# A change to a kernel

A Trainium2 kernel in raw Bass. Each change is traced through the code before it is run; then its result is given, and at the end why.

## The inputs

From the reference program:

~~~python
kernel_name = 'mk_adaln_ffn_d2_seqx_r8_e472f6'
~~~

The reference program's inputs, by name, type and shape:

~~~text
x: float32 [32, 128, 128]
cond_1024: float32 [32, 128]
L0_cond_gate_w: float32 [384, 4]
L0_cond_gate_b: float32 [4]
L0_cond_time_w: float32 [128, 8]
L0_cond_time_b: float32 [8]
L0_cond_ew1: float32 [4, 128, 512]
L0_cond_eb1: float32 [4, 512]
L0_cond_ew2: float32 [4, 512, 128]
L0_cond_eb2: float32 [4, 128]
L0_cond_sw1: float32 [128, 512]
L0_cond_sb1: float32 [512]
L0_cond_sw2: float32 [512, 128]
L0_cond_sb2: float32 [128]
L0_ffn_w_router: float32 [128, 8]
L0_ffn_w_gating: float32 [128, 8]
L0_ffn_w_gate: float32 [8, 128, 512]
L0_ffn_w_up: float32 [8, 128, 512]
L0_ffn_w_down: float32 [8, 512, 128]
L1_cond_W_router: float32 [8, 256]
L1_cond_router_bias: float32 [8]
L1_cond_s_w1: float32 [2, 256, 128]
L1_cond_s_w3: float32 [2, 256, 128]
L1_cond_s_w2: float32 [2, 128, 256]
L1_cond_r_w1: float32 [8, 128, 128]
L1_cond_r_w2: float32 [8, 128, 128]
L1_ffn_U1: float32 [128, 32]
L1_ffn_V1: float32 [32, 512]
L1_ffn_b1: float32 [512]
L1_ffn_U2: float32 [512, 32]
L1_ffn_V2: float32 [32, 128]
L1_ffn_b2: float32 [128]
~~~

## The kernel

This version passes the check below. Parts that the changes do not touch are left out, as marked.

~~~python
from contextlib import ExitStack
import concourse.bass as bass
from concourse import mybir
ALU = mybir.AluOpType
ACT = mybir.ActivationFunctionType
F32 = mybir.dt.float32
F32R = mybir.dt.float32r
AX = mybir.AxisListType.X
P = 128
NB = 32
NT = NB * P
BLK = 512
NBLK = NT // BLK
SEG = (0, 42, 86, 128)
LATE = NBLK - 3
LAG = 5
NH = LAG + 1
NS = 4
NG = 3
NZ = 4
NO = 2
WARM = 2
# ... lines 23 to 30 stand in the diff
SMALL = _at
SOON = SM["m2"][1]
AW = 1024
BW = 1536
UP = 2048
# ... lines 36 to 43 stand in the diff
NR = 3
LOW = slice(64, 96)
# ... lines 46 to 52 stand in the diff
        self.sem, self.at = sem, {}
    def add(self, key):
        self.at[key] = len(self.at) + 1
    def of(self, key):
        return self.sem, self.at[key]
def plan():
    items = []
    for blk in range(FRONT):
# ... lines 61 to 63 left out
    for blk in range(FRONT, NBLK):
        items += [Item("A", blk, 0, f, f == 3) for f in range(4)]
    for ex in range(8):
        for blk in range(NBLK):
# ... lines 68 to 83 left out
def bc(ap, axis, shape):
    return ap.unsqueeze(axis).to_broadcast(shape)
def build(nc, x_d, small_d, pack_d, wa_d, wb_d, wc_d, wf_d, scr_d, wup_d, wdown_d, out_d):
    with ExitStack() as ctx:
        def sb(name, shape, dt=F32, c=None):
            return (c or ctx).enter_context(nc.sbuf_tensor(name, shape, dt))
        def sem(name):
            return ctx.enter_context(nc.semaphore(name))
# ... lines 92 to 98 stand in the diff
        ST = sb("ST", [P, 2, BW])
        CWB = sb("CWB", [P, 2, 4 * BLK])
        HH = sb("HH", [P, NH, BLK], F32R)
        HL = sb("HL", [P, NH, BLK], F32R)
        TMP = sb("TMP", [P, 2, BLK])
# ... lines 104 to 109 left out
        small4 = sb("small4", [P, 16, 4])
        pairs = sb("pairs", [P, 2, 4, NPAIR])
        WP = sb("WP", [P, NPAIR])
        index = sb("index", [P, NGRP, 9], mybir.dt.int32)
        sc = sb("sc", [P, NB])
        q0 = sb("q0", [P, 256])
        q1 = sb("q1", [P, 128])
        q2 = sb("q2", [P, 256])
        q3 = sb("q3", [P, 256])
        q4 = sb("q4", [P, 128])
        r0 = sb("r0", [P, 32])
# ... lines 121 to 127 stand in the diff
        GWD = sb("GWD", [P, NR, DROW], F32R, actx)
        WM = sb("WM", [P, 2, BLK], F32, actx)
        actx.close()
        Hf = sb("Hf", [P, NS, BLK])
        FOLD = sb("FOLD", [P, 12, 32])
        WBH1 = sb("WBH1", [P, BW], F32R)
        WBL1 = sb("WBL1", [P, BW], F32R)
# ... lines 135 to 143 stand in the diff
        QS = sb("QS", [P, BLK], F32R)
        ps = [ctx.enter_context(nc.psum_tensor(f"ps{i}", [P, BLK], F32)) for i in range(8)]
        WBH, WBL = [WBH0, WBH1], [WBL0, WBL1]
        zb, ob, ab = ps[0:NZ], ps[NZ:NZ + NO], ps[NZ + NO:8]
        def S(name):
            return sm[:, SM[name][0]:SM[name][1]]
# ... lines 150 to 152 left out
        f_x = [sem(f"f_x{i}") for i in range(NBLK)]
        f_sm, f_sm2, f_pack = sem("f_sm"), sem("f_sm2"), sem("f_pack")
# ... lines 155 to 160 left out
        f_gx, f_gu, f_gd = [[sem(f"{n}{i}") for i in range(NR)] for n in ("f_gx", "f_gu", "f_gd")]
# ... lines 162 to 165 left out
        s_z = sem("s_z")
        s_down = sem("s_down")
        s_small = sem("s_small")
        s_act = sem("s_act")
        s_prod = sem("s_prod")
        s_gated = sem("s_gated")
        s_hi_act, s_hi_dve = sem("s_hi_act"), sem("s_hi_dve")
        s_lo_dve, s_lo_pool = sem("s_lo_dve"), sem("s_lo_pool")
        s_wa_hi, s_wa_lo, s_wa0_lo = sem("s_wa_hi"), sem("s_wa_lo"), sem("s_wa0_lo")
        s_w_hi, s_w_lo, s_u2 = sem("s_w_hi"), sem("s_w_lo"), sem("s_u2")
# ... lines 176 to 181 stand in the diff
        s_chain, s_gp, s_ein, s_exp, s_q4, s_tanh = [sem(n) for n in ("s_chain", "s_gp", "s_ein", "s_exp", "s_q4",
                                                                      "s_tanh")]
        s_gw, s_wr = sem("s_gw"), sem("s_wr")
        s_seg, s_sel, s_pairs, s_index, s_wm = [sem(n) for n in ("s_seg", "s_sel", "s_pairs", "s_index", "s_wm")]
        items = plan()
        slots = len(items) + LAG + 20
        for k, it in enumerate(items):
# ... lines 189 to 191 left out
        for n, it in enumerate(real):
            it.n = n
        pos = {(it.kind, it.blk, it.ex, it.f): it for it in real}
        downs = {}
        for it in real:
# ... lines 197 to 206 left out
        def when(times, after=0):
# ... lines 208 to 237 left out
        first_load = 19
# ... lines 239 to 245 stand in the diff
        fill_b |= {first_b[ex - 1] + 2: ex for ex in range(2, 8)}
# ... lines 247 to 253 left out
        for it in real:
# ... lines 255 to 268 left out
        for it in real:
# ... lines 270 to 290 left out
        def hidden(it):
            if it.kind in "AGF":
# ... lines 293 to 299 stand in the diff
                return s_gated, n_gated[it.n]
            if it.inplace:
# ... lines 302 to 311 left out
        for it in real:
            if it.kind != "F":
                key = (it.kind, it.blk, it.ex) if it.kind in "AGB" else ("C", it.blk)
# ... lines 315 to 319 left out
        def o_free(u):
            return (s_fin, u + 1) if u < n_units_ab else (s_ps, u - n_units_ab + 1)
        t_of = {}
        for it in real:
# ... lines 324 to 330 stand in the diff
        small = Order(s_small)
# ... lines 332 to 421 left out
        def ph_free(key):
            before = [k for k, v in ph.at.items() if v == ph.at[key] - 1]
# ... lines 424 to 433 left out
        for key in st_fills[1]:
            st_count[key] += 1
        def st_split(key):
            if key[0] == "B":
# ... lines 438 to 444 stand in the diff
            for ex in range(8):
                free = pos["R", b - 1, ex, 0].k if b else done("B", 4 * (ex // 4) + 3, 7, 3)
                gate_slots.setdefault(max(scr_slots["B", b // 4], free) + 1, []).append((b, ex))
        def gate_place(ex):
# ... lines 449 to 457 stand in the diff
                wh, wl = expert_weights(0 if it.kind == "A" else it.blk % NR + 1, 0)
# ... lines 459 to 478 left out
        def result_bias(g):
            return GWD[:, g % NR, 1024:1025].bitcast(F32)
        def result_mask(g):
            return GWD[:, g % NR, 1025:DROW].bitcast(F32)
# ... lines 483 to 487 left out
        def sync_program(e):
# ... lines 489 to 501 left out
            for k in range(slots):
# ... lines 503 to 524 left out
                for i, h in spilled.get(k, []):
                    d = wdown_d if h else wup_d
                    w = (GWD if h else GWU)[:, (i - 1) % NR, 0:1024]
# ... lines 528 to 536 stand in the diff
                    e.wait_ge(s_index, 1)
                    found = []
                    for g in range(NR):
                        found.append(sources(g))
# ... lines 541 to 551 stand in the diff
                if k in load_d:
                    g = load_d[k]
                    e.wait_ge(s_fin, pos["G", g - NR, 0, 3].u + 1)
                    load_down(e, g, found[g])
                if k in fill_b:
                    ex = fill_b[k]
                    slot = ex % 2
# ... lines 559 to 574 left out
                if k in fill_c:
                    i = fill_c[k]
                    slot = i % 2
# ... lines 578 to 589 left out
                if LAG <= k < len(items) + LAG and items[k - LAG]:
                    it = items[k - LAG]
                    if it.kind == "B" and it.last and it.blk % 4 == 3 and it.ex < 7:
                        g = it.blk // 4
                        e.wait_ge(s_fin, it.u + 1)
                        src = scr_d[0, g].rearrange("(e t) k -> e (t k)", e=8)[it.ex + 1].partition_broadcast(P)
                        e.dma_start(CWB[:, g, :], src).then_inc(f_cw[g], 16)
            for b in range(NBLK):
# ... lines 598 to 619 stand in the diff
                mm = e.matmul(ps[NZ - 1][:, :], AC[:, 4 * FRONT, :], block_sums(FRONT), start=i == 0, stop=i == WARM - 1)
            mm.then_inc(s_warm, 1)
            for k in range(slots):
                if k == g_in:
                    bk = ab_bank("gl")
# ... lines 625 to 632 left out
                if k == g_sort:
                    bk = ab_bank("t")
# ... lines 635 to 639 left out
                if k == g_table:
                    bk = ab_bank("t")
                    e.wait_ge(s_pairs, 1)
                    for x in range(4):
                        mm = e.matmul(bk[:, 264:264 + NPAIR], S("sample")[0:NB, :], pairs[0:NB, 0, x, :], start=x == 0,
                                      stop=x == 3)
                    mm.then_inc(s_small, 1)
# ... lines 647 to 653 stand in the diff
                                      start=x == 0, stop=x == 3)
                    mm.then_inc(s_small, 1)
                if k == text + 2:
                    e.wait_ge(*ab_free("text"))
                    e.wait_ge(s_gp, 2)
                    e.matmul(ab_bank("text")[:, 0:256], S("ones"), q0[:, 0:256], start=True, stop=True).then_inc(
                        s_small, 1)
                if k in route_a:
                    for b in route_a[k]:
                        bk = ab_bank(("A", "half", b // 4))
# ... lines 664 to 675 left out
                if k in route_b:
                    b = route_b[k]
                    bk = ab_bank(("B", b))
# ... lines 679 to 692 left out
                if k == fold:
                    bk = ab_bank("fold")
# ... lines 695 to 701 left out
                if k in last_mm:
                    b = last_mm[k]
                    bk = ab_bank(("y", b))
# ... lines 705 to 711 left out
        def up(e, it):
            for j, z in enumerate(it.z):
                if z >= NZ:
                    e.wait_ge(*z_free(z - NZ))
                elif z == NZ - 1:
                    e.wait_ge(s_warm, 1)
                if it.kind == "F":
                    if it.f == 0:
                        e.wait_ge(s_ps, it.blk + 1)
# ... lines 721 to 735 stand in the diff
                if it.kind == "S" and it.blk == 0 and fresh:
                    e.wait_ge(*w_hi.of("v2"))
                    e.wait_ge(s_u2, 4)
                if fresh and it.kind == "A":
                    if it.blk < NBLK - 2:
                        e.wait_ge(s_x_hi, it.blk + 1)
# ... lines 742 to 753 left out
                if fresh and it.kind == "A":
                    if it.blk == 0:
                        e.wait_ge(s_x_lo0, 1)
                    elif it.blk < NBLK - 2:
# ... lines 758 to 763 stand in the diff
                    e.wait_ge(s_b_lo, it.blk + 1)
                e.matmul(o, wh, tokens(it, 1), start=False, stop=True).then_inc(s_z, 1)
        def down(e, it):
            hs, n = it.n % NH, it.cols
            if it.kind in "SRF":
                bk = q_bank(it.blk) if it.kind == "F" else ob[it.u % NO]
# ... lines 770 to 782 left out
            bk = ob[it.u % NO]
# ... lines 784 to 801 left out
        def scalar_program(e):
# ... lines 803 to 813 left out
            for k in range(slots):
                if k == g_exp:
                    e.wait_ge(s_ein, 1)
                    e.activation(small4[0:NB, 5, :], small4[0:NB, 4, :], ACT.Exp).then_inc(s_exp, 1)
# ... lines 818 to 824 stand in the diff
                    u = q2[:, 0:256].rearrange("p (t c e) -> p t c e", c=2, e=8)
# ... lines 826 to 840 left out
                if k in low_rank:
                    b = low_rank[k]
                    e.wait_ge(s_down, pos["R", b, 7, 0].n + 1)
                    if ph_free(("P", b)):
                        e.wait_ge(*ph_free(("P", b)))
                    e.activation(PH[:, :], ob[pos["R", b, 7, 0].u % NO][:, :], ACT.Copy).then_inc(s_ph, 1)
                if k in read_q:
                    b = read_q[k]
# ... lines 849 to 854 stand in the diff
                    e.wait_ge(s_z, z + 1)
                    if it.kind in "AGF":
                        if not it.inplace:
                            e.wait_ge(*lo[it.n - NS])
                        if it.kind == "F":
                            bias = col("b1", it.f)
                        elif it.kind == "A":
                            bias = col("sb1", it.f)
# ... lines 863 to 869 stand in the diff
                    else:
                        if sg_free(it):
                            e.wait_ge(*sg_free(it))
                        e.activation(Sg[:, it.n % NG, :], zb[z % NZ][:, :], ACT.Silu).then_inc(s_act, 1)
                if 1 <= k <= len(items) and items[k - 1] and items[k - 1].hi_act:
                    it = items[k - 1]
                    e.wait_ge(*hidden(it))
                    if it.n >= NH:
                        e.wait_ge(s_down, it.n - NH + 1)
                    e.activation(HH[:, it.n % NH, 0:it.cols], hidden_place(it), ACT.Copy).then_inc(s_hi_act, 1)
                for it in read.get(k, ()):
                    if it.kind == "A" and it.blk < FRONT:
# ... lines 882 to 889 stand in the diff
                n_chain[0] += 1
                i.then_inc(s_chain, 1)
            def after():
                e.wait_ge(s_chain, n_chain[0])
            def gates(k):
                bk, bj = ab_bank("gl"), ab_bank("t")
# ... lines 896 to 904 stand in the diff
                    xv = XT[:, :, :].rearrange("p k n -> p (k n)").rearrange("p (b t) -> p b t", t=P)
                    if i == 0:
                        for b in range(4 * h, 4 * h + 4):
                            e.wait_ge(f_x[b], 16)
# ... lines 909 to 918 left out
                    e.scalar_tensor_tensor(out=sc[:, :], in0=sc[:, :], scalar=1.0, in1=S("cond"), op0=ALU.add,
                                           op1=ALU.mult).then_inc(s_gp, 1)
                if k == text:
                    e.tensor_tensor(q0[:, 0:256].rearrange("p (b e) -> p b e", e=8), bc(S("cond"), 2, [P, NB, 8]),
                                    bc(S("wrt"), 1, [P, NB, 8]), ALU.mult).then_inc(s_gp, 1)
# ... lines 924 to 949 left out
                if k == g_top:
# ... lines 951 to 960 left out
                    link(e.tensor_reduce(one(6), rank2, AX, ALU.max))
                    after()
# ... lines 963 to 987 stand in the diff
                    after()
                    e.tensor_tensor(pairs[0:NB, 0, :, :], bc(S("slot")[0:NB, :], 1, shape), bc(key, 2, shape),
                                    ALU.is_equal).then_inc(s_pairs, 1)
# ... lines 991 to 1007 left out
                if k == g_gate + 1:
                    shape = [NB, 4, NPAIR]
                    after()
                    e.wait_ge(s_pairs, 1)
# ... lines 1012 to 1047 stand in the diff
                u = q2[:, 0:256].rearrange("p (t c e) -> p t c e", c=2, e=8)
                w = q3[:, 0:256].rearrange("p (t c e) -> p t c e", c=2, e=8)
# ... lines 1050 to 1083 left out
                    e.tensor_copy(q3[:, 0:P], ab_bank(("A", "turn", g))[:, 0:P]).then_inc(s_ab, 1)
            def choose(g, k):
                s3 = [P, 16, 8]
                s, sel, rk = pick_place(g)
                hot = q1[:, 0:128].rearrange("p (t e) -> p t e", e=8)
# ... lines 1089 to 1147 left out
            def finish(it):
                bk = ob[it.u % NO]
                e.wait_ge(s_down, it.n + 1)
                if it.kind == "A":
                    e.wait_ge(*acc_done(NGRP - 1))
                    e.scalar_tensor_tensor(out=block_sums(it.blk), in0=bk[:, :], scalar=col("sb2"),
                                           in1=block_sums(it.blk), op0=ALU.add, op1=ALU.add).then_inc(s_fin, 1)
                    return
                t = t_of[it.kind, it.blk, it.ex]
# ... lines 1157 to 1168 stand in the diff
                    if g == 0 and it.ex == 0:
                        e.wait_ge(f_first[it.blk], 16)
                    elif it.blk % 4 == 0:
# ... lines 1172 to 1185 stand in the diff
                    b = split_a[k]
                    e.wait_ge(s_a_hi, b + 1)
                    e.tensor_tensor(XL[:, b, :], block_sums(b), XH[:, b, :].bitcast(F32), ALU.subtract).then_inc(
# ... lines 1189 to 1192 left out
                    e.tensor_copy(LR[:, 16 * g:16 * g + 16, :], ab_bank(("A", "half", g))[:, 0:256].rearrange(
                        "p (t e) -> p t e", e=16)).then_inc(s_ab, 1)
# ... lines 1195 to 1252 left out
                    e.scalar_tensor_tensor(out=PS[:, b % 2, :], in0=PH[:, :].bitcast(F32), scalar=col("m2"),
                                           in1=ob[pos["R", b, 7, 0].u % NO][:, :], op0=ALU.mult,
                                           op1=ALU.add).then_inc(s_ps, 1)
# ... lines 1256 to 1260 left out
                    e.scalar_tensor_tensor(out=QS[:, :], in0=PH[:, :].bitcast(F32), scalar=col("m2"),
                                           in1=q_bank(b)[:, :], op0=ALU.mult, op1=ALU.add).then_inc(s_ab, 1)
# ... lines 1263 to 1277 left out
                if k < len(items) and items[k] and items[k].kind == "R":
# ... lines 1279 to 1281 left out
                    e.wait_ge(*lo[it.n - NS])
                    e.tensor_tensor(Hf[:, it.n % NS, :], zb[it.z[0] % NZ][:, :], gate_place(it.ex),
# ... lines 1284 to 1290 stand in the diff
                            e.wait_ge(s_down, it.n - NH + 1)
                        e.tensor_copy(h, f).then_inc(s_hi_dve, 1)
                    if not it.lo_pool:
                        e.wait_ge(*hi[it.n])
                        e.tensor_tensor(l, f, h.bitcast(F32), ALU.subtract).then_inc(s_lo_dve, 1)
# ... lines 1296 to 1298 left out
        def gpsimd_program(e):
            e.memset(AC[:, 4 * FRONT:4 * FRONT + 4, :], 0.0).then_inc(s_zero, 1)
            e.memset(AC[:, 4 * FRONT + 4:NB + 4, :], 0.0).then_inc(s_zero, 1)
            e.wait_ge(s_wa_hi, 2)
# ... lines 1303 to 1309 stand in the diff
                    c = slice(h * 512, h * 512 + 512)
                    wh, wl = expert_weights(i, h)
                    e.wait_ge(f_st[1] if i == 1 else f_wa[i], 16)
                    if i > NR:
                        e.wait_ge(f_wex[i - NR - 1], 32)
                    e.tensor_copy(wh, stage_a[i][:, c]).then_inc(s_wa_hi, 1)
                    e.wait_ge(s_wa_hi, 2 * i + h + 1)
# ... lines 1317 to 1326 stand in the diff
                    e.wait_ge(*w_hi.of(("B", ex, j)))
                    e.tensor_tensor(WBL[ex % 2][:, c], ST[:, ex % 2, c], WBH[ex % 2][:, c].bitcast(F32),
                                    ALU.subtract).then_inc(s_w_lo, 1)
# ... lines 1330 to 1343 left out
                if k == folded + 1:
# ... lines 1345 to 1349 left out
                    e.tensor_tensor(WD[:, :, 3, :], FOLD[:, :, :], WD[:, :, 0, :].bitcast(F32),
# ... lines 1351 to 1365 stand in the diff
                    e.tensor_tensor(HL[:, it.n % NH, :], Hf[:, it.n % NS, :], HH[:, it.n % NH, :].bitcast(F32),
                                    ALU.subtract).then_inc(s_lo_pool, 1)
                for it in read.get(k, ()):
                    if it.kind == "G":
                        t = t_of["G", it.blk, 0]
# ... lines 1371 to 1377 stand in the diff
                        t = t_of["B", it.blk, it.ex]
                        e.wait_ge(s_fin, it.u + 1)
                        e.wait_ge(*acc_done(t - 1))
                        e.tensor_tensor(XT[:, it.blk, :], XT[:, it.blk, :], TMP[:, t % 2, :], ALU.add).then_inc(
# ... lines 1382 to 1384 left out
        def _(e):
            sync_program(e)
        @block.tensor
        def _(e):
            tensor_program(e)
        @block.scalar
        def _(e):
            scalar_program(e)
        @block.vector
        def _(e):
            vector_program(e)
        @block.gpsimd
        def _(e):
            gpsimd_program(e)
def kernel(**inputs):
# ... lines 1400 to 1407 left out
    def cols(v):
        return v.reshape(-1, P).T
    def every(v):
        return np.broadcast_to(v.reshape(1, -1), (P, v.size))
    x = a["x"][:, perm, :].reshape(NT, P).T
    part = np.arange(P)[:, None] // 32
    wr = a["L1_cond_W_router"]
    small = {
        "gw": rows(a["L0_cond_gate_w"]), "tw": a["L0_cond_time_w"], "wrx": wr[:, :P].T, "wrt": wr[:, P:].T,
        "rw": np.concatenate([a["L0_ffn_w_router"], a["L0_ffn_w_gating"]], 1),
        "gb": every(a["L0_cond_gate_b"]), "tb": every(a["L0_cond_time_b"]), "rb": every(a["L1_cond_router_bias"]),
# ... lines 1419 to 1426 stand in the diff
        "ident": np.eye(P, dtype=f32), "ones": np.ones((P, P), f32),
    }
    small = np.concatenate([small[n] for n in SM], 1)
# ... lines 1430 to 1462 left out
~~~

## The check

Each version is built for the chip and then run in the instruction-level simulator with its race detector on. The run must end, and the outputs must be finite and agree with the reference within bounds. A version can fail by a data race, a semaphore race, a deadlock, NaN or inf, wrong values, a read of memory that it has not written, or a refusal by the build. The simulator fills memory that was never written with NaN and refuses most reads of bytes that still belong to an earlier tile. The race detector takes semaphore waits and drains, with what follows from them, as order. Queue order serves between TensorE's matmuls and transposes, except in the row-tile case below; on another engine it does not order a compute instruction's write after an earlier compute instruction's read, whatever the distance. It also counts as data races, when nothing orders them, two engines on one PSUM bank and 32-partition quadrant, reads included; two matmuls from different row tiles of one tiling mode into one bank and quadrant; and two Pool instructions in which different Q7 cores both read or both write the same 16 partitions, the cores being counted from each operand's start partition. A wait on an engine's compute instruction covers its earlier compute instructions. Most reads of SBUF or PSUM bytes last written under another tensor's name are refused, padding included.

## Change 1, to the kernel above

~~~diff
--- before.py
+++ after.py
@@ -23,8 +23,8 @@
 SM = {}
 _at = 0
 for _name, _n in [("gw", 12), ("tw", 8), ("wrx", 8), ("wrt", 8), ("rw", 16), ("gb", 4), ("tb", 8), ("rb", 8),
-                  ("sb1", 4), ("sb2", 1), ("b1", 4), ("b2", 1), ("cond", 32), ("desc8", 8), ("four", 32),
-                  ("tri4", 16), ("group", 19), ("m2", 1), ("slot", 76), ("tri32", 32), ("sample", 128),
+                  ("sb1", 4), ("sb2", 1), ("b1", 4), ("b2", 1), ("cond", 32), ("desc8", 8),
+                  ("group", 13), ("m2", 1), ("slot", 68), ("upto", 160), ("tri32", 32), ("sample", 128),
                   ("ident", 128), ("ones", 128)]:
     SM[_name] = (_at, _at + _n)
     _at += _n
@@ -36,8 +36,14 @@
 DN = 1536
 FW = 1184
 BIG = 3e38
-NGRP = 19
-NPAIR = 4 * NGRP
+FULL, HALVES = 13, 8
+NGRP = FULL + HALVES
+NPAIR = 4 * FULL + 2 * HALVES
+def group_order():
+    full = [(4 * i, 4, i) for i in range(FULL)]
+    half = [(4 * FULL + 2 * i, 2, FULL + i) for i in range(HALVES)]
+    return [(full if c == "F" else half).pop(0) for c in "FFFHFHFFHFHFFHFHFHFFH"]
+GROUPS = group_order()
 FRONT = 6
 UROW = 1024 + 4
 DROW = 1024 + 1 + P
@@ -46,7 +52,7 @@
 class Item:
     def __init__(self, kind, blk, ex, f, last):
         self.kind, self.blk, self.ex, self.f, self.last = kind, blk, ex, f, last
-        self.cols = BLK
+        self.cols = GROUPS[blk][1] * P if kind == "G" else BLK
         self.inplace = kind in "AG" or (kind == "F" and blk >= LATE and f % 2 == 1)
 class Order:
     def __init__(self, sem):
@@ -92,7 +98,7 @@
         XT = sb("XT", [P, NBLK, BLK])
         XHL = sb("XHL", [P, NBLK, 2, BLK], F32R)
         XH, XL = XHL[:, :, 0, :], XHL[:, :, 1, :]
-        XS = XHL[:, :, :, :].rearrange("p b a (s t) -> p (b a s t)", t=P).rearrange("p (s a t) -> p s a t", a=2, t=P)
+        XSAMPLE = XT[:, :, :].rearrange("p b n -> p (b n)").rearrange("p (s t) -> p s t", t=P)
         sm = sb("sm", [P, SMALL])
         WBH0 = sb("WBH0", [P, BW], F32R)
         WBL0 = sb("WBL0", [P, BW], F32R)
@@ -121,7 +127,8 @@
         r1 = sb("r1", [P, 32])
         r2 = sb("r2", [P, 32])
         actx = ctx.enter_context(ExitStack())
-        GX = sb("GX", [P, NR, 4, 2, P], F32R, actx)
+        GX = sb("GX", [P, NR, BLK], F32, actx)
+        GHL = sb("GHL", [P, 2, 2, BLK], F32R, actx)
         AC = sb("AC", [P, NB + 4, P], F32, actx)
         WAS = sb("WAS", [P, 2, 2, 512], F32R, actx)
         GWU = sb("GWU", [P, NR, UROW], F32R, actx)
@@ -135,9 +142,9 @@
         WCH = sb("WCH", [P, UP], F32R)
         WCL = sb("WCL", [P, UP], F32R)
         V2S = sb("V2S", [P, P], F32R)
+        V1S = sb("V1S", [P, BLK], F32R)
         Sg = sb("Sg", [P, NG, BLK])
         WD = sb("WD", [P, 12, 4, 32], F32R)
-        V1S = sb("V1S", [P, BLK], F32R)
         U2S = sb("U2S", [P, 4, 4, 32], F32R)
         PH = sb("PH", [P, BLK], F32R)
         PS = sb("PS", [P, 2, BLK], F32R)
@@ -176,6 +183,7 @@
         s_fold, s_wd = sem("s_fold"), sem("s_wd")
         s_x_hi, s_x_lo0, s_x_lo, s_x_end = sem("s_x_hi"), sem("s_x_lo0"), sem("s_x_lo"), sem("s_x_end")
         s_a_hi, s_a_lo = sem("s_a_hi"), sem("s_a_lo")
+        s_g_hi, s_g_lo = sem("s_g_hi"), sem("s_g_lo")
         s_b_hi, s_b_lo = sem("s_b_hi"), sem("s_b_lo")
         s_fin, s_acc = sem("s_fin"), sem("s_acc")
         s_ab, s_ph, s_ps = sem("s_ab"), sem("s_ph"), sem("s_ps")
@@ -239,7 +247,9 @@
         split_x = {0: (2, 3), 7: (4,), 15: (5,)}
         g_in, g_best, g_top, g_exp, g_sort, g_key, g_pairs = 9, 10, 11, 12, 13, 14, 15
         g_table, g_gate, g_index, g_gates, g_weight = 17, 16, 18, 20, 21
-        split_end = {8: 6, 12: 7}
+        split_end = {pos["G", 2, 0, 0].k: (6, 0), pos["G", 2, 0, 2].k: (6, 1), pos["G", 6, 0, 0].k: (7, 0),
+                     pos["G", 6, 0, 2].k: (7, 1)}
+        split_g = {pos["G", g - 1, 0, 1].k if g else pos["G", 0, 0, 0].k - 1: g for g in range(NGRP)}
         first_b = [pos["B", 0, ex, 0].k for ex in range(8)]
         text = first_b[2]
         fill_b = {pos["G", 8, 0, 0].k: 0, first_b[0] + LAG + 10: 1}
@@ -293,7 +303,7 @@
                 return s_act, it.n + 1
             return (s_gated, n_gated[it.n]) if it.kind == "R" else (s_prod, n_prod[it.n])
         def hidden_place(it):
-            return zb[it.z[0] % NZ][:, :] if it.inplace else Hf[:, it.n % NS, :]
+            return zb[it.z[0] % NZ][:, 0:it.cols] if it.inplace else Hf[:, it.n % NS, :]
         def z_free(z):
             it, j = z_users[z]
             if it.kind == "R":
@@ -324,7 +334,7 @@
             if it.kind in "GB" and it.last:
                 t_of[it.kind, it.blk, it.ex] = len(t_of)
         def acc_done(t):
-            return s_acc, 4 * (t + 1) if t < NGRP else 3 * NGRP + t + 1
+            return s_acc, sum(GROUPS[g][1] for g in range(min(t + 1, NGRP))) + max(0, t + 1 - NGRP)
         def acc_a(b):
             return acc_done(NGRP - 1) if b < FRONT else (s_fin, pos["A", b, 0, 3].u + 1)
         ab_of, ab_done = {}, Order(s_ab)
@@ -438,7 +448,8 @@
                 return w_lo.of(("B", key[1], 2))
             return [w_lo.of(("C", 0, 512)), w_lo.of(("C", 1, 512)), small.of("fold"), w_hi.of("v2")][key[1]]
         last_a = pos["A", NBLK - 1, 0, 3].n + 1
-        load_x = {pos["G", g - NR, 0, 3].k + 1: g for g in range(NR, NGRP)}
+        load_x = {pos["G", g - NR, 0, 1].k: g for g in range(NR, NGRP)}
+        load_u = {pos["G", g - NR, 0, 3].k + 1: g for g in range(NR, NGRP)}
         load_d = {pos["G", g - NR, 0, 3].k + LAG + 1: g for g in range(NR, NGRP)}
         gate_slots = {}
         for b in range(NBLK):
@@ -449,9 +460,9 @@
             return CWB[:, ex // 4, (ex % 4) * BLK:(ex % 4) * BLK + BLK]
         stage_a = [ST[:, 0, 0:AW], ST[:, 1, 0:AW], CWB[:, 0, 0:AW], CWB[:, 0, AW:2 * AW], CWB[:, 1, 0:AW]]
         def tokens(it, part):
-            if it.kind == "G":
-                return GX[:, it.blk % NR, :, part, :]
-            return XS[:, 4 * it.blk:4 * it.blk + 4, part, :] if it.kind == "A" else XHL[:, it.blk, part, :]
+            return GHL[:, it.blk % 2, part, 0:it.cols] if it.kind == "G" else XHL[:, it.blk, part, :]
+        def tokens_loaded(g):
+            return f_gx[g % NR], 16 * sum(GROUPS[i][1] for i in range(g % NR, g + 1, NR))
         def up_weights(it, j):
             if it.kind in "AG":
                 a = it.f * P
@@ -528,9 +539,8 @@
                     e.wait_ge(s_wa_lo, 2 * i + h)
                     e.dma_start(d[i - 1, :, 0:1024], w.bitcast(F32)).then_inc(f_wex[i - 1], 16)
                 if k == first_load:
-                    e.wait_ge(s_x_hi, NBLK - 2)
-                    e.wait_ge(s_x_lo, NBLK - 3)
-                    e.wait_ge(s_x_end, 4)
+                    for b in range(NBLK):
+                        e.wait_ge(f_x[b], 16)
                     for i in range(4):
                         e.wait_ge(f_wex[i], 32)
                     e.wait_ge(f_pack, 32)
@@ -541,11 +551,15 @@
                         load_up(e, g, found[g])
                         load_tokens(e, g, found[g])
                         load_down(e, g, found[g])
+                    e.wait_ge(s_index, 2)
                     found.append(sources(NR))
                 if k in load_x:
                     g = load_x[k]
+                    e.wait_ge(s_g_lo, g - NR + 1)
+                    load_tokens(e, g, found[g])
+                if k in load_u:
+                    g = load_u[k]
                     e.wait_ge(s_act, pos["G", g - NR, 0, 3].n + 1)
-                    load_tokens(e, g, found[g])
                     load_up(e, g, found[g])
                     if g + 1 < NGRP:
                         found.append(sources(g + 1))
@@ -598,22 +612,21 @@
                 e.wait_ge(f_out[b], 16)
         def indices(engine, g, a, b, most):
             _, v = nc.values_load_multi_w_load_instructions(
-                index[0:1, g, a:b], engines=(engine,), min_val=0, max_val=most,
+                index[0:1, GROUPS[g][2], a:b], engines=(engine,), min_val=0, max_val=most,
                 skip_runtime_bounds_check_because="the table counts 32 samples and 4 experts and is clamped")
             return v
         def sources(g):
-            return indices(mybir.EngineType.SP, g, 0, 4, NB - 1) + indices(mybir.EngineType.SP, g, 4, 5, 3)
+            return indices(mybir.EngineType.SP, g, 0, GROUPS[g][1], NB - 1) + indices(mybir.EngineType.SP, g, 4, 5, 3)
         def load_tokens(e, g, v):
-            for j in range(4):
-                e.dma_start(GX[:, g % NR, j, :, :].bitcast(F32).rearrange("p a t -> p (a t)"),
-                            XS[:, bass.ds(v[j], 1), :, :].bitcast(F32).rearrange("p s a t -> p (s a t)")).then_inc(
-                                f_gx[g % NR], 16)
+            for j in range(GROUPS[g][1]):
+                e.dma_start(GX[:, g % NR, j * P:j * P + P],
+                            XSAMPLE[:, bass.ds(v[j], 1), :].rearrange("p s t -> p (s t)")).then_inc(f_gx[g % NR], 16)
         def load_up(e, g, v):
             e.dma_start(GWU[:, g % NR, :].bitcast(F32),
-                        wup_d[bass.ds(v[4], 1)].rearrange("x p n -> (x p) n")).then_inc(f_gu[g % NR], 16)
+                        wup_d[bass.ds(v[-1], 1)].rearrange("x p n -> (x p) n")).then_inc(f_gu[g % NR], 16)
         def load_down(e, g, v):
             e.dma_start(GWD[:, g % NR, :].bitcast(F32),
-                        wdown_d[bass.ds(v[4], 1)].rearrange("x p n -> (x p) n")).then_inc(f_gd[g % NR], 16)
+                        wdown_d[bass.ds(v[-1], 1)].rearrange("x p n -> (x p) n")).then_inc(f_gd[g % NR], 16)
         def tensor_program(e):
             e.wait_ge(s_zero, 1)
             for i in range(WARM):
@@ -647,7 +660,7 @@
                 if k == g_gates:
                     bk = ab_bank("t")
                     e.wait_ge(*small.of("table"))
-                    e.wait_ge(s_index, 1)
+                    e.wait_ge(s_index, 2)
                     e.wait_ge(s_pairs, 2)
                     for x in range(4):
                         mm = e.matmul(bk[:, 264 + NPAIR:264 + 2 * NPAIR], S("ones")[0:NB, :], pairs[0:NB, 1, x, :],
@@ -721,15 +734,13 @@
                     e.matmul(zb[z % NZ][:, :], V1S[:, it.f * P:it.f * P + P], PS[:, it.blk % 2, :], start=True,
                              stop=True).then_inc(s_z, 1)
                     continue
-                o = zb[z % NZ][:, :]
-                if it.kind in "AG":
-                    o = o.rearrange("p (s t) -> p s t", t=P)
+                o = zb[z % NZ][:, 0:it.cols]
                 wh, wl = up_weights(it, j)
                 fresh = it.f == 0 and j == 0 and it.ex == 0
                 if it.kind == "A" and it.blk == 0 and it.f == 0:
                     e.wait_ge(s_wa_hi, 1)
                 if it.kind == "G" and it.f == 0:
-                    e.wait_ge(f_gx[it.blk % NR], 64 * (it.blk // NR + 1))
+                    e.wait_ge(s_g_hi, it.blk + 1)
                     e.wait_ge(f_gu[it.blk % NR], 16 * (it.blk // NR + 1))
                 if it.kind == "B" and it.blk == 0 and it.f == 0:
                     e.wait_ge(*w_hi.of(("B", it.ex, j)))
@@ -758,6 +769,8 @@
                         e.wait_ge(s_x_lo, it.blk)
                     else:
                         e.wait_ge(s_x_end, 2 * it.blk - 10)
+                if fresh and it.kind == "G":
+                    e.wait_ge(s_g_lo, it.blk + 1)
                 if fresh and it.kind == "B":
                     e.wait_ge(s_a_lo, it.blk + 1)
                 if fresh and it.kind == "S":
@@ -818,7 +831,7 @@
                 if k in split_a:
                     b = split_a[k]
                     e.wait_ge(*acc_a(b))
-                    e.wait_ge(s_z, pos["G", NGRP - 1, 0, 3].z[0] + 1 if b < FRONT else pos["A", b, 0, 3].z[0] + 1)
+                    e.wait_ge(s_z, pos["A", b, 0, 3].z[0] + 1)
                     e.activation(XH[:, b, :], block_sums(b), ACT.Copy).then_inc(s_a_hi, 1)
                 if k in exp_a:
                     g = exp_a[k]
@@ -849,6 +862,13 @@
                     e.wait_ge(s_down, pos["F", b, 0, 3].n + 1)
                     e.wait_ge(*ph_free(("Q", b)))
                     e.activation(PH[:, :], q_bank(b)[:, :], ACT.Copy).then_inc(s_ph, 1)
+                if k in split_g:
+                    g = split_g[k]
+                    c = slice(0, GROUPS[g][1] * P)
+                    e.wait_ge(*tokens_loaded(g))
+                    if g >= 2:
+                        e.wait_ge(s_z, pos["G", g - 2, 0, 3].z[0] + 1)
+                    e.activation(GHL[:, g % 2, 0, c], GX[:, g % NR, c], ACT.Copy).then_inc(s_g_hi, 1)
                 if k < len(items) and items[k]:
                     it = items[k]
                     z = it.z[0]
@@ -863,7 +883,7 @@
                         else:
                             bias = biases(it.blk)[:, it.f:it.f + 1]
                             e.wait_ge(f_gu[it.blk % NR], 16 * (it.blk // NR + 1))
-                        e.activation(hidden_place(it), zb[z % NZ][:, :], ACT.Gelu_apprx_tanh,
+                        e.activation(hidden_place(it), zb[z % NZ][:, 0:it.cols], ACT.Gelu_apprx_tanh,
                                      bias=bias).then_inc(s_act, 1)
                     elif it.kind == "R":
                         e.activation(zb[z % NZ][:, :], zb[z % NZ][:, :], ACT.Gelu).then_inc(s_act, 1)
@@ -882,8 +902,6 @@
                         e.wait_ge(s_down, it.n + 1)
                         e.activation(block_sums(it.blk), ob[it.u % NO][:, :], ACT.Identity,
                                      bias=col("sb2")).then_inc(s_fin, 1)
-        def xs(b):
-            return XT[:, b, :].rearrange("p (s t) -> p s t", t=P)
         def vector_program(e):
             n_chain = [0]
             def link(i):
@@ -896,9 +914,12 @@
                 v = lambda i: bk[0:NB, 4 * i:4 * i + 4]
                 u = lambda i: small4[0:NB, i, :]
                 one = lambda i: small4[0:NB, 8 + i // 4, i % 4:i % 4 + 1]
-                mod, hot, sel, nq, first, wgt, key = small4[0:NB, 0:2, :], u(2), u(3), u(6), u(7), v(22), v(23)
+                mod, hot, sel, wgt, key = small4[0:NB, 0:2, :], u(2), u(3), v(22), v(23)
                 logit, scaled, shifted, prob, rank1, rest, rank2, both = [v(i) for i in (4, 5, 6, 10, 11, 12, 13, 14)]
                 diff, ex = u(4), u(5)
+                spare4 = small4[0:NB, 11:16, :].rearrange("p a b -> p (a b)")
+                fours, twos, full, most, room, at4 = [spare4[:, a:b] for a, b in ((0, 5), (5, 10), (10, 14), (14, 18))] + [
+                    u(6), u(7)]
                 desc = S("desc8")[0:NB, 4:8]
                 if 2 <= k <= 7:
                     h, i = (k - 2) // 3, (k - 2) % 3
@@ -963,25 +984,45 @@
                     e.scalar_tensor_tensor(out=sel, in0=rank2, scalar=one(6), in1=hot, op0=ALU.is_equal,
                                            op1=ALU.add).then_inc(s_sel, 1)
                 if k == g_key:
-                    more = pairs[0:NB, 0, 0, 0:32].rearrange("p (e j) -> p e j", j=8)
-                    upto = bk[0:NB, 64:80].rearrange("p (e j) -> p e j", j=4)
+                    shape = [NB, 5, 4, 8]
+                    more = pairs[0:NB, 0, :, :].rearrange("p x s -> p (x s)")[:, 0:160].rearrange(
+                        "p (a e j) -> p a e j", a=5, e=4)
+                    upto = S("upto")[0:NB, :].rearrange("p (a e j) -> p a e j", a=5, e=4)
+                    count, rank = bj[0:NB, 260:264], bj[0:NB, 256:260]
+                    odd, left, low, at2, end = [v(i) for i in (24, 25, 26, 27, 28)]
+                    def before(out, number):
+                        wide = bc(bc(number, 1, [NB, 5, 4]), 3, shape)
+                        link(e.tensor_tensor(more, wide, upto, ALU.is_gt))
+                        after()
+                        link(e.tensor_reduce(out, more.rearrange("p a e j -> p a (e j)"), AX, ALU.add))
+                        after()
+                    e.wait_ge(f_sm2, 16)
                     e.wait_ge(*small.of("sort"))
-                    link(e.tensor_tensor(more, bc(bj[0:NB, 260:264], 2, [NB, 4, 8]),
-                                         S("four")[0:NB, :].rearrange("p (e j) -> p e j", j=8), ALU.is_gt))
-                    after()
-                    link(e.tensor_reduce(nq, more, AX, ALU.add))
-                    after()
-                    link(e.tensor_tensor(upto, S("tri4")[0:NB, :].rearrange("p (e j) -> p e j", j=4),
-                                         bc(nq, 1, [NB, 4, 4]), ALU.mult))
-                    after()
-                    link(e.tensor_reduce(v(20), upto, AX, ALU.add))
-                    after()
-                    link(e.tensor_tensor(first, v(20), nq, ALU.subtract))
-                    after()
-                    link(e.scalar_tensor_tensor(out=v(21), in0=first, scalar=4.0, in1=bj[0:NB, 256:260], op0=ALU.mult,
+                    before(fours, count)
+                    link(e.tensor_tensor(full, fours[:, 1:5], fours[:, 0:4], ALU.subtract))
+                    link(e.tensor_scalar(room, fours[:, 0:4], -1.0, float(FULL), ALU.mult, ALU.add))
+                    link(e.tensor_scalar(odd, count, 2.0, 3.0, ALU.mult, ALU.add))
+                    after()
+                    link(e.scalar_tensor_tensor(out=most, in0=room, scalar=0.0, in1=full, op0=ALU.max, op1=ALU.min))
+                    link(e.scalar_tensor_tensor(out=at4, in0=fours[:, 0:4], scalar=4.0, in1=rank, op0=ALU.mult,
                                                 op1=ALU.add))
                     after()
-                    link(e.tensor_tensor(key, v(21), sel, ALU.mult))
+                    link(e.scalar_tensor_tensor(out=left, in0=most, scalar=-8.0, in1=odd, op0=ALU.mult, op1=ALU.add))
+                    link(e.scalar_tensor_tensor(out=end, in0=most, scalar=4.0, in1=rank, op0=ALU.mult, op1=ALU.is_ge))
+                    link(e.scalar_tensor_tensor(out=low, in0=most, scalar=-4.0, in1=rank, op0=ALU.mult, op1=ALU.add))
+                    after()
+                    before(twos, left)
+                    link(e.scalar_tensor_tensor(out=at2, in0=twos[:, 0:4], scalar=2.0, in1=low, op0=ALU.mult, op1=ALU.add))
+                    after()
+                    link(e.scalar_tensor_tensor(out=at4, in0=at4, scalar=float(4 * FULL), in1=at2, op0=ALU.subtract,
+                                                op1=ALU.subtract))
+                    after()
+                    link(e.tensor_tensor(at4, at4, end, ALU.mult))
+                    after()
+                    link(e.scalar_tensor_tensor(out=key, in0=at2, scalar=float(4 * FULL), in1=at4, op0=ALU.add,
+                                                op1=ALU.add))
+                    after()
+                    link(e.tensor_tensor(key, key, sel, ALU.mult))
                 if k == g_pairs:
                     shape = [NB, 4, NPAIR]
                     e.wait_ge(f_sm2, 16)
@@ -1012,36 +1053,40 @@
                     e.tensor_tensor(pairs[0:NB, 1, :, :], pairs[0:NB, 0, :, :], bc(wgt, 2, shape),
                                     ALU.mult).then_inc(s_pairs, 1)
                 if k == g_gate + 1:
-                    shape = [1, NGRP, 4]
                     past = q1[0:1, 0:4 * NGRP].rearrange("p (g e) -> p g e", e=4)
-                    link(e.tensor_tensor(past, bc(bk[0:1, 80:84], 1, shape), bc(S("group")[0:1, :], 2, shape),
-                                         ALU.is_le))
+                    for a, n, upto in ((0, FULL, fours), (FULL, HALVES, twos)):
+                        shape = [1, n, 4]
+                        link(e.tensor_tensor(past[:, a:a + n, :], bc(upto[0:1, 1:5], 1, shape),
+                                             bc(S("group")[0:1, 0:n], 2, shape), ALU.is_le))
                     after()
                     link(e.tensor_reduce(q1[0:1, 100:100 + NGRP], past, AX, ALU.add))
                     after()
                     link(e.tensor_scalar(index[0:1, :, 4], q1[0:1, 100:100 + NGRP], 3.0, None, ALU.min))
                 if k == g_index:
-                    table = bj[0:1, 264:264 + NPAIR].rearrange("p (g s) -> p g s", s=4)
                     e.wait_ge(*small.of("table"))
-                    after()
-                    link(e.tensor_scalar(index[0:1, :, 0:4], table, float(NB), float(NB - 1), ALU.add, ALU.min))
-                    after()
-                    spare = q1[0:1, 0:NPAIR].rearrange("p (g s) -> p g s", s=4)
-                    link(e.scalar_tensor_tensor(out=spare, in0=table, scalar=0.0, in1=bc(S("group")[0:1, 0:4], 1, [1, NGRP, 4]),
-                                                op0=ALU.is_equal, op1=ALU.mult))
-                    after()
-                    e.scalar_tensor_tensor(out=index[0:1, :, 5:9], in0=table, scalar=float(NB), in1=spare, op0=ALU.add,
-                                           op1=ALU.add).then_inc(s_index, 1)
+                    for a, n, m, r in ((0, FULL, 4, 0), (4 * FULL, HALVES, 2, FULL)):
+                        table = bj[0:1, 264 + a:264 + a + n * m].rearrange("p (g s) -> p g s", s=m)
+                        after()
+                        link(e.tensor_scalar(index[0:1, r:r + n, 0:m], table, float(NB), float(NB - 1), ALU.add, ALU.min))
+                        spare = q1[0:1, a:a + n * m].rearrange("p (g s) -> p g s", s=m)
+                        link(e.scalar_tensor_tensor(out=spare, in0=table, scalar=0.0,
+                                                    in1=bc(S("group")[0:1, 0:m], 1, [1, n, m]), op0=ALU.is_equal,
+                                                    op1=ALU.mult))
+                        after()
+                        e.scalar_tensor_tensor(out=index[0:1, r:r + n, 5:5 + m], in0=table, scalar=float(NB), in1=spare,
+                                               op0=ALU.add, op1=ALU.add).then_inc(s_index, 1)
                 if k == g_weight:
                     e.wait_ge(*small.of("gates"))
                     e.tensor_copy(WP[:, :], bj[:, 264 + NPAIR:264 + 2 * NPAIR]).then_inc(s_ab, 1)
                 if k in split_end:
-                    b = split_end[k]
-                    e.wait_ge(f_x[b], 16)
-                    e.tensor_copy(XS[:, 4 * b:4 * b + 4, 0, :], xs(b)).then_inc(s_x_end, 1)
-                    e.wait_ge(s_x_end, 2 * b - 11)
-                    e.tensor_tensor(XS[:, 4 * b:4 * b + 4, 1, :], xs(b), XS[:, 4 * b:4 * b + 4, 0, :].bitcast(F32),
-                                    ALU.subtract).then_inc(s_x_end, 1)
+                    b, part = split_end[k]
+                    if part == 0:
+                        e.wait_ge(f_x[b], 16)
+                        e.tensor_copy(XH[:, b, :], XT[:, b, :]).then_inc(s_x_end, 1)
+                    else:
+                        e.wait_ge(s_x_end, 2 * b - 11)
+                        e.tensor_tensor(XL[:, b, :], XT[:, b, :], XH[:, b, :].bitcast(F32), ALU.subtract).then_inc(
+                            s_x_end, 1)
             def soft(g, k):
                 v = LR[:, 16 * g:16 * g + 16, :].rearrange("p t (c e) -> p t c e", c=2)
                 s4 = [P, 16, 2, 8]
@@ -1157,12 +1202,13 @@
                 if t >= 2:
                     e.wait_ge(*acc_done(t - 2))
                 if it.kind == "G":
+                    n = it.cols
                     if it.blk == 0:
                         e.wait_ge(s_fin, FRONT)
                     e.wait_ge(f_gd[it.blk % NR], 16 * (it.blk // NR + 1))
                     e.wait_ge(s_wm, it.blk + 1)
-                    e.scalar_tensor_tensor(out=TMP[:, t % 2, :], in0=bk[:, :], scalar=result_bias(it.blk),
-                                           in1=WM[:, it.blk % 2, :], op0=ALU.add, op1=ALU.mult).then_inc(s_fin, 1)
+                    e.scalar_tensor_tensor(out=TMP[:, t % 2, 0:n], in0=bk[:, 0:n], scalar=result_bias(it.blk),
+                                           in1=WM[:, it.blk % 2, 0:n], op0=ALU.add, op1=ALU.mult).then_inc(s_fin, 1)
                 else:
                     g = it.blk // 4
                     q = CWB[:, g, (it.blk % 4) * BLK:(it.blk % 4) * BLK + BLK]
@@ -1172,14 +1218,14 @@
                         e.wait_ge(f_cw[g], 16 * (it.ex + g))
                     e.tensor_tensor(TMP[:, t % 2, :], bk[:, :], q, ALU.mult).then_inc(s_fin, 1)
             e.wait_ge(f_x[0], 16)
-            e.tensor_copy(XS[:, 0:4, 0, :], xs(0)).then_inc(s_x_hi, 1)
+            e.tensor_copy(XH[:, 0, :], XT[:, 0, :]).then_inc(s_x_hi, 1)
             e.wait_ge(s_x_hi, 1)
-            e.tensor_tensor(XS[:, 0:4, 1, :], xs(0), XS[:, 0:4, 0, :].bitcast(F32), ALU.subtract).then_inc(s_x_lo0, 1)
+            e.tensor_tensor(XL[:, 0, :], XT[:, 0, :], XH[:, 0, :].bitcast(F32), ALU.subtract).then_inc(s_x_lo0, 1)
             e.wait_ge(s_wa_hi, 1)
             wh, wl = expert_weights(0, 0)
             e.tensor_tensor(wl, stage_a[0][:, 0:512], wh.bitcast(F32), ALU.subtract).then_inc(s_wa0_lo, 1)
             e.wait_ge(f_x[1], 16)
-            e.tensor_copy(XS[:, 4:8, 0, :], xs(1)).then_inc(s_x_hi, 1)
+            e.tensor_copy(XH[:, 1, :], XT[:, 1, :]).then_inc(s_x_hi, 1)
             for k in range(slots):
                 gates(k)
                 if k in split_a:
@@ -1284,7 +1330,8 @@
                                     ALU.mult).then_inc(s_gated, 1)
                 if 1 <= k <= len(items) and items[k - 1]:
                     it = items[k - 1]
-                    h, f, l = HH[:, it.n % NH, :], hidden_place(it), HL[:, it.n % NH, :]
+                    c = slice(0, it.cols)
+                    h, f, l = HH[:, it.n % NH, c], hidden_place(it), HL[:, it.n % NH, c]
                     if not it.hi_act:
                         e.wait_ge(*hidden(it))
                         if it.n >= NH:
@@ -1303,7 +1350,7 @@
             wh, wl = expert_weights(0, 1)
             e.tensor_tensor(wl, stage_a[0][:, 512:AW], wh.bitcast(F32), ALU.subtract).then_inc(s_wa_lo, 1)
             e.wait_ge(s_x_hi, 2)
-            e.tensor_tensor(XS[:, 4:8, 1, :], xs(1), XS[:, 4:8, 0, :].bitcast(F32), ALU.subtract).then_inc(s_x_lo, 1)
+            e.tensor_tensor(XL[:, 1, :], XT[:, 1, :], XH[:, 1, :].bitcast(F32), ALU.subtract).then_inc(s_x_lo, 1)
             for k in range(slots):
                 if k in split_wa:
                     i, h = split_wa[k]
@@ -1317,10 +1364,9 @@
                     e.tensor_tensor(wl, stage_a[i][:, c], wh.bitcast(F32), ALU.subtract).then_inc(s_wa_lo, 1)
                 for b in split_x.get(k, ()):
                     e.wait_ge(f_x[b], 16)
-                    e.tensor_copy(XS[:, 4 * b:4 * b + 4, 0, :], xs(b)).then_inc(s_x_hi, 1)
+                    e.tensor_copy(XH[:, b, :], XT[:, b, :]).then_inc(s_x_hi, 1)
                     e.wait_ge(s_x_hi, b + 1)
-                    e.tensor_tensor(XS[:, 4 * b:4 * b + 4, 1, :], xs(b), XS[:, 4 * b:4 * b + 4, 0, :].bitcast(F32),
-                                    ALU.subtract).then_inc(s_x_lo, 1)
+                    e.tensor_tensor(XL[:, b, :], XT[:, b, :], XH[:, b, :].bitcast(F32), ALU.subtract).then_inc(s_x_lo, 1)
                 if k in split_wb:
                     ex, j = split_wb[k]
                     c = slice(j * 512, j * 512 + 512)
@@ -1351,15 +1397,24 @@
                                     ALU.subtract).then_inc(s_wd, 1)
                 if LAG <= k < len(items) + LAG and items[k - LAG] and items[k - LAG].kind == "G" and items[k - LAG].f == 1:
                     g = items[k - LAG].blk
-                    shape = [P, 4, P]
+                    first, n, _ = GROUPS[g]
+                    shape = [P, n, P]
                     if g == 0:
                         e.wait_ge(*ab_done.of("t"))
                     if g >= 2:
                         e.wait_ge(s_fin, pos["G", g - 2, 0, 3].u + 1)
                     e.wait_ge(f_gd[g % NR], 16 * (g // NR + 1))
-                    e.tensor_tensor(WM[:, g % 2, :].rearrange("p (s t) -> p s t", t=P), bc(result_mask(g), 1, shape),
-                                    bc(WP[:, 4 * g:4 * g + 4], 2, shape), ALU.mult).then_inc(s_wm, 1)
-                    v = indices(mybir.EngineType.Pool, g, 5, 9, NB + 3)
+                    e.tensor_tensor(WM[:, g % 2, 0:n * P].rearrange("p (s t) -> p s t", t=P),
+                                    bc(result_mask(g), 1, shape), bc(WP[:, first:first + n], 2, shape),
+                                    ALU.mult).then_inc(s_wm, 1)
+                    v = indices(mybir.EngineType.Pool, g, 5, 5 + n, NB + 3)
+                if k in split_g:
+                    g = split_g[k]
+                    c = slice(0, GROUPS[g][1] * P)
+                    e.wait_ge(*tokens_loaded(g))
+                    e.wait_ge(s_g_hi, g + 1)
+                    e.tensor_tensor(GHL[:, g % 2, 1, c], GX[:, g % NR, c], GHL[:, g % 2, 0, c].bitcast(F32),
+                                    ALU.subtract).then_inc(s_g_lo, 1)
                 if 1 <= k <= len(items) and items[k - 1] and items[k - 1].lo_pool:
                     it = items[k - 1]
                     e.wait_ge(*hi[it.n])
@@ -1371,7 +1426,7 @@
                         e.wait_ge(s_fin, it.u + 1)
                         if t:
                             e.wait_ge(*acc_done(t - 1))
-                        for j in range(4):
+                        for j in range(GROUPS[it.blk][1]):
                             acc = AC[:, bass.ds(v[j], 1), :].rearrange("p s t -> p (s t)")
                             e.tensor_tensor(acc, acc, TMP[:, t % 2, j * P:j * P + P], ALU.add).then_inc(s_acc, 1)
                     if it.kind == "B":
@@ -1419,8 +1474,8 @@
         "sb1": cols(a["L0_cond_sb1"]),
         "sb2": cols(a["L0_cond_sb2"]), "b1": cols(a["L1_ffn_b1"]), "b2": cols(a["L1_ffn_b2"]),
         "cond": a["cond_1024"].T,
-        "desc8": every(np.arange(8, 0, -1, dtype=f32)), "tri4": every(np.tril(np.ones((4, 4), f32))),
-        "four": every(np.tile(np.arange(0, 32, 4, dtype=f32), 4)), "group": every(np.arange(NGRP, dtype=f32)),
+        "desc8": every(np.arange(8, 0, -1, dtype=f32)), "group": every(np.arange(FULL, dtype=f32)),
+        "upto": every(np.where(np.arange(4)[:, None] < np.arange(5)[:, None, None], np.arange(3, 35, 4), 999).astype(f32)),
         "slot": every(np.arange(1, NPAIR + 1, dtype=f32)), "tri32": np.pad(np.triu(np.ones((NB, NB), f32)), [(0, P - NB), (0, 0)]),
         "sample": np.repeat(np.arange(P, dtype=f32)[:, None] - NB, P, 1),
         "m2": -(part == 1).astype(f32),
~~~

### Trace

1. Hunks in order.
- Constants: `four`/`tri4` go, `upto` 160 arrives, `group` 13, `slot` 68. `NGRP` 21, `NPAIR` 68, `GROUPS`; `Item.cols` is 256 for half groups.
- Buffers: `XS` becomes `XSAMPLE` over `XT`; `GX` becomes raw F32, `GHL` added; `V1S` moved.
- `s_g_hi`, `s_g_lo`; `split_end` moved to G slots, `split_g` added; `hidden_place`, `acc_done` sized by columns.
- Sync: `load_x` split from `load_u`, `first_load` waits replaced, `s_index` goes to 2.
- PE: G reads `GHL`, `o` is 0:cols, new waits.
- Scalar: `split_a` wait shortened, hi split of G added.
- Vector: new key arithmetic, index loops, `split_end` halves, cols in finish and lo.
- Pool: lo split of G, `WM` and accumulation by group size. Host tables.

2. Group string. "FFFHFHFFHFHFFHFHFHFFH" has 21 letters, H at 3, 5, 8, 10, 13, 15, 17, 20: 8 H, 13 F. Both lists are exactly consumed. `NPAIR` = 52+16 = 68. Bank "t" ends at 264+136 = 400 of 512 columns. `q1` uses 0:84 and 100:121 of 128.

3. Are 13 full and 8 half groups always enough? The old 19 groups fit 64 pairs over 4 experts (16+3). Floors of count/4 sum to 13..16. Sum 13: remainders 3,3,3,3 take 8 halves. Sum 14: one spilled full takes 2, remainders 3,3,1,1 take 6: 8. Sum 15: 4+4 = 8. Sum 16: 6. It fits.

4. Key values. `upto` broadcasts (4,1)<(5,1,1) to (5,4,8) = 160, thresholds 3..31 with `is_gt`, so `fours[a]` is the sum of floors for e<a. `most` = min(max(13-fours,0), full). `left` = 2(count-4most)+3; the floor of a quarter gives ceil(r/2): r=1 gives 1, 2 gives 1, 3 gives 2, 15 gives 8 (33>31). Ranks count from 1, since the old key was `4*first+rank` against slots 1.. . `end` = 4most ≥ rank; key is then at4, otherwise 52+at2. An expert past the room has most=0 and `end` 0. Values close.

5. Does any Vector instruction take two PSUM tensors? The Trainium skill's PSUM page says the second would read as zeros. `fours`, `twos`, `full`, `most`, `room`, `at4`, `sel` lie in `small4` (SBUF); `rank`, `count` and `odd..end`, `key` are PSUM. Pairs: at4 (fours, rank); left (most, odd); end and low (most, rank); at2 (twos, low); at4 (at4, at2); at4 (at4, end); key (at2, at4); key (key, sel). One PSUM input each. `before` has left in PSUM, `upto` in SBUF.

6. Same-engine order. Each dependent stage has `after()`; `before` ends with one, and `more` is rewritten only after its reduce was waited for. `room`, `full`, `odd` precede one `after()`, then `most`, `at4`; another, then left/end/low; another, then the second `before`. Is `spare4`, rows 11..15, disjoint from `one`? Visible `one(6)` is row 9; other uses are omitted. `upto` lies past `SOON`, and `e.wait_ge(f_sm2, 16)` was added.

7. Index. First trip writes rows 0..12, columns 0:4 and 5:9; the second rows 13..20, columns 0:2 and 5:7. `spare` ranges are 0:52 and 52:68, so the second trip does not touch what the first final op reads. Sync after `s_index` ≥ 1 reads rows 0..2 only (FFF); group 3 is row 13, read after `e.wait_ge(s_index, 2)`. Column 4 of all rows was written before. Pool reads 5:5+n after `ab_done.of("t")`, and the gates matmul behind it waits `s_index` 2. Unwritten columns of half rows are never read.

8. `GX` ring. Loads 0..2 at slot 19; `load_x` g=3 at G0 f1 waits `s_g_lo` ≥ 1. Pool's lo waited for `s_g_hi`, so both readers of the slot are done. `tokens_loaded(3)` = 16(4+2) = 96 on `f_gx[0]`; the load for g=6 cannot start before group 3 was split, so no other increment can meet that wait. g=20: slot 2, sums of groups 2, 5, 8, 11, 14, 17, 20. `found[3]` exists; `found[4]` is appended at G0 f3+1, before G1 f1.

9. `GHL` ring. Group g overwrites g%2 after `s_z` of G(g-2) f3, by which PE has read both parts; Pool's lo follows `s_g_hi`. PE waits `s_g_hi` at f 0 and, `fresh`, `s_g_lo` before the third matmul. Raw tokens are split on Scalar and Pool, both SBUF. Reads cover exactly columns c. Closed by `e.wait_ge(s_g_lo, it.blk + 1)`.

10. Can the new waits form a cycle? Scalar at G(g-1) f1 waits PE for G(g-2) f3, two slots back; Pool waits Scalar in that slot; Sync's load for g+3 comes at G(g) f1, after. For g=0, Scalar at G0-1 waits tokens that need `s_index` 2 (slot 18), `f_x`, `f_wex`, `f_pack`, none printed as needing Scalar's later slots. No cycle appears.

11. `XT` as DMA source: `f_x` of all blocks is waited on by Sync. The printed later write, Pool's B addition, follows Pool's own `tokens_loaded(20)`. `XH` is no longer a gather source, so `split_a` needs only A's last `s_z`; the old G wait may go. `split_end`: increments 1, 2 for block 6 and 3, 4 for block 7, matching `2*b-11` and PE's `2*it.blk-10`; PE order puts blocks 6 and 7 after G.

12. Overlays, bytes from the start of `actx`: GX 0..6144, GHL ..14336, AC ..32768, WAS ..40960, GWU ..53296, then GWD and WM. Second phase: Hf ..8192, FOLD ..9728, WBH1 ..15872, WBL1 ..22016, WCH ..30208, WCL ..38400, V2S ..38912, V1S ..40960, Sg ..47104, WD ..53248, U2S ..55296, QS ends 63488. Hf now covers part of GHL slot 0. Its B writes follow `s_z` of B, after PE's reads of G20, which waited on both split engines. WCL now covers AC row 31 (block 7), previously only dump row 35. WCL's fill lines are omitted; `XL` of block 7 is needed by the B layer, and C weights serve after it. V1S sits on the end of WAS, next to V2S; Sg still begins at GWU, so its relation is unchanged. U2S gains 48 bytes of GWU slot 2, used in the G phase only. Nothing printed shows an unordered overlay.

13. Space. `actx` grows 2048, `sm` 392, `index` 72; `pairs` and `WP` shrink 288. About 2.2 KiB. Printed tensors come to about 201,200 of some 212,992 bytes; six lines of allocations are omitted, so the total cannot be formed.

14. Accumulation. `acc_done` after group 3 is 14, after all 68, then one per B unit; Pool increments once per j. WM, TMP and HH/HL use 0:n, and `WP[:, first:first+n]` matches slots 52+2i. `down` already takes `n = it.cols`; its matmul lines are omitted. Registers on both queues become fewer: SP 89 against 95, Pool 68 against 76.

15. Weighing. No printed fault. The riskiest new access is the reuse of `GHL` slots, closed by Scalar's wait on `s_z` of G(g-2) f3 with `s_g_hi`/`s_g_lo` behind it. What remains is unseen: space and the fill of WCL. The forecast is a pass.

Verdict before the run: it passes the check (chance of passing: 79 in 100).

### Result

The version passed the check.

## Why change 1 passed

A near version failed with a data race:

~~~text
RaceCondition: Single-core race (core 0)
WRITE(Sg) without proper synchronization with prior op READ(WAS) which is PE instruction #734, but this WRITE is only synchronized with PE instructions through #729.
Prior Instruction I-2578 :  PE Matmult out=[dt.float32@ps4_set:[[512, 128], [1, 512]]] in=[dt.float32r@HH_set+2048:[[3072, 128], [1, 512]], dt.float32r@WAS_set+1536:[[2048, 128], [1, 128]]] start_tensor_calc=False stop_tensor_calc=False tile_size=(128, 128) tile_position=(0, 0) 
[cut]
~~~

From that version to this one:

~~~diff
--- before.py
+++ after.py
@@ -143,7 +143,7 @@
         WCL = sb("WCL", [P, UP], F32R)
         V2S = sb("V2S", [P, P], F32R)
+        V1S = sb("V1S", [P, BLK], F32R)
         Sg = sb("Sg", [P, NG, BLK])
         WD = sb("WD", [P, 12, 4, 32], F32R)
-        V1S = sb("V1S", [P, BLK], F32R)
         U2S = sb("U2S", [P, 4, 4, 32], F32R)
         PH = sb("PH", [P, BLK], F32R)
~~~

The place most easily broken is the end of `WAS`. Counted from the start of `actx`: `GX` 6144 bytes, `GHL` to 14336, `AC` to 32768, `WAS` to 40960, then `GWU`. The later tensors reuse these bytes, and `V2S` ends at 38912.

In the near version `Sg` follows `V2S`, so its first 2048 bytes are the last row of `WAS`. The message fits: offset 1536, in 4-byte elements, is byte 6144 of `WAS`, which is 38912. The reader, PE #734, takes `HH` and writes `ps4`, an `ob` bank: a down matmul. The writer is likely the `ACT.Silu` activation into `Sg`. Its printed `e.wait_ge(s_z, z + 1)` counts up matmuls; down matmuls trail them by `LAG`. The message says the write is ordered only after PE through #729.

`V1S = sb("V1S", [P, BLK], F32R)` ahead of `Sg` occupies exactly 38912 to 40960, so `Sg` begins at 40960, on `GWU`, clear of `WAS`. Those bytes now go to `V1S`, which the printed matmuls read only for F items. Its fill lines are left out; the run found no race there.

The deciding rule, from the message: an overlaying write on another engine than the old reader's needs a wait covering that reader. Queue order on PE alone, without a wait that covers the old reader, orders nothing on another engine.

The trace in hindsight. Step 12 decided it: it placed `V1S` on the end of `WAS` and `Sg` at `GWU`, and its byte sums for them recount correctly. It did not say which reads of `WAS` outlast the waits on `s_z`, and step 15 ranked `GHL` reuse as the riskiest access instead.

Step 12 is false in "GWU slot 2, used in the G phase only": `w = (GWD if h else GWU)[:, (i - 1) % NR, 0:1024]` makes slot 2 also a staging buffer for i = 3, spilled before `first_load`. Step 10 is false in "tokens that need `s_index` 2": Sync issues the loads of groups 0 to 2 after `e.wait_ge(s_index, 1)`, and `e.wait_ge(s_index, 2)` comes behind them, so the tokens of group 0 need only 1; the conclusion of no cycle does not depend on it.

Steps 6, 12 and 13 rested partly on left-out lines: the other uses of `one`, the `WCL` fill and the remaining allocations. The pass settles these doubts for the checker, not for the chip.

To carry over. When a tensor in a region that later tensors reuse changes size, recompute both layouts in bytes, and for each new overlap check that the writer's wait covers the old reader's last instruction, such as a down matmul that trails the up matmuls the wait counts.
